# A change to a kernel

A Trainium2 kernel in Tile for eight cores. Each change is traced through the code before it is run; then its result is given, and at the end why.

## The inputs

From the reference program:

~~~python
kernel_name = 'mk_macaron_d1_jaxref_r8_4e8ae1'
~~~

The reference program's inputs, by name, type and shape, before any split over the cores:

~~~text
L0_attn_x: bfloat16 [4, 512, 128]
L0_attn_in_proj_w: bfloat16 [512, 128]
L0_attn_conv_w: bfloat16 [256, 1, 4]
L0_attn_conv_b: bfloat16 [256]
L0_attn_x_proj_w: bfloat16 [40, 256]
L0_attn_dt_proj_w: bfloat16 [256, 8]
L0_attn_dt_proj_b: bfloat16 [256]
L0_attn_A_log: bfloat16 [256, 16]
L0_attn_D: bfloat16 [256]
L0_attn_out_proj_w: bfloat16 [128, 256]
L0_ffn_gate_w: bfloat16 [8, 128]
L0_ffn_w1: bfloat16 [8, 512, 128]
L0_ffn_w2: bfloat16 [8, 128, 512]
L0_ffn_w3: bfloat16 [8, 512, 128]
~~~

## The kernel

This version passes the check below.

~~~python
from itertools import zip_longest
from concourse import mybir
import concourse.bass as bass
F32 = mybir.dt.float32
BF = mybir.dt.bfloat16
I32 = mybir.dt.int32
U32 = mybir.dt.uint32
AF = mybir.ActivationFunctionType
OP = mybir.AluOpType
AX = mybir.AxisListType
ET = mybir.EngineType
ALL8 = [list(range(8))]
def input_shard_spec():
    return {
        "L0_attn_x": (("core_a", "core_b"), "hbm", None),
        "L0_attn_A_log": ("hbm", None),
        "L0_attn_dt_proj_w": ("hbm", None),
        "L0_attn_dt_proj_b": ("hbm",),
        "L0_attn_D": ("hbm",),
    }
def weave(*gens):
    for _ in zip_longest(*gens):
        pass
def run(gen):
    for _ in gen:
        pass
def kernel(tc, ins, outs):
    nc = tc.nc
    ins = {k: v[(slice(None),) * len(v.shape)] for k, v in ins.items()}
    with tc.sbuf_pool(name="w", bufs=1) as wp, tc.sbuf_pool(name="a", bufs=1) as ap, \
            tc.sbuf_pool(name="d", bufs=3) as dp, tc.psum_pool(name="ps", bufs=1) as ps:
        with tc.manual_schedule(engines={ET.PE, ET.Activation, ET.DVE, ET.SP}):
            body(tc, nc, ins, outs, wp, ap, dp, ps)
def body(tc, nc, ins, outs, wp, ap, dp, ps):
    V, S, G, T = nc.vector, nc.scalar, nc.gpsimd, nc.tensor
    def pbank(tag="h", bufs=4, dt=F32, shape=(128, 512)):
        return ps.tile(list(shape), dt, name="ps_" + tag, tag=tag, bufs=bufs)
    def mbank(dt=F32, shape=(128, 512)):
        return pbank(tag="m", bufs=1, dt=dt, shape=shape)
    def ybank(shape=(128, 512)):
        return pbank(tag="y", bufs=1, shape=shape)
    def abank(shape=(128, 512)):
        return pbank(tag="acc", bufs=2, shape=shape)
    x_bf = ap.tile([128, 2, 128], BF, name="x_bf")
    gw = wp.tile([8, 128], BF, name="gw")
    w1T = wp.tile([128, 1, 4096], BF, name="w1T")
    w3T = wp.tile([128, 1, 4096], BF, name="w3T")
    w2T = wp.tile([128, 4, 1024], BF, name="w2T")
    w1f = ins["L0_ffn_w1"].rearrange("e f h -> (e f) h")
    w3f = ins["L0_ffn_w3"].rearrange("e f h -> (e f) h")
    w2f = ins["L0_ffn_w2"].rearrange("e h f -> (e h) f")
    alog = wp.tile([128, 16], BF, name="alog")
    ipn = wp.tile([128, 4, 128], BF, name="ipn")
    opn = wp.tile([128, 256], BF, name="opn")
    xpn = wp.tile([32, 256], BF, name="xpn")
    xp8 = wp.tile([8, 256], BF, name="xp8")
    dtw = wp.tile([128, 8], BF, name="dtw")
    cw = wp.tile([128, 2, 4], BF, name="cw")
    vec = wp.tile([128, 4], BF, name="vec")
    def ld1(dst, src, a, b):
        nc.sync.dma_start_transpose(out=dst[:, :, a * 512:b * 512], in_=src[a * 512:b * 512])
    def ld2(a, b):
        nc.sync.dma_start_transpose(out=w2T[:, :, a * 128:b * 128], in_=w2f[a * 128:b * 128])
    nc.sync.dma_start(out=x_bf[:], in_=ins["L0_attn_x"].rearrange("b (j p) c -> p (b j) c", p=128))
    nc.scalar.dma_start(out=gw[:], in_=ins["L0_ffn_gate_w"])
    nc.scalar.dma_start(out=alog[:], in_=ins["L0_attn_A_log"])
    ld1(w1T, w1f, 0, 2)
    ld1(w1T, w1f, 2, 5)
    nc.sync.dma_start(out=ipn[:], in_=ins["L0_attn_in_proj_w"].rearrange("(c p) h -> p c h", p=128))
    nc.sync.dma_start(out=cw[:], in_=ins["L0_attn_conv_w"].rearrange("(c p) o k -> p c (o k)", p=128))
    ld1(w1T, w1f, 5, 8)
    ld1(w3T, w3f, 0, 4)
    nc.sync.dma_start(out=dtw[:], in_=ins["L0_attn_dt_proj_w"])
    nc.sync.dma_start(out=xpn[:], in_=ins["L0_attn_x_proj_w"][8:40])
    nc.sync.dma_start(out=xp8[:], in_=ins["L0_attn_x_proj_w"][0:8])
    ld2(0, 4)
    nc.sync.dma_start(out=opn[:], in_=ins["L0_attn_out_proj_w"])
    nc.sync.dma_start(out=vec[:, 0:2], in_=ins["L0_attn_conv_b"].rearrange("(c p) -> p c", p=128))
    ld1(w3T, w3f, 4, 8)
    nc.sync.dma_start(out=vec[:, 2:3], in_=ins["L0_attn_dt_proj_b"].rearrange("(p o) -> p o", o=1))
    nc.sync.dma_start(out=vec[:, 3:4], in_=ins["L0_attn_D"].rearrange("(p o) -> p o", o=1))
    ld2(4, 6)
    ld2(6, 8)
    S.preload_act_table_set("natural_log_exp_and_others")
    eps_t = wp.tile([128, 1], F32, name="eps_t")
    V.memset(eps_t[:], 1e-5)
    ones = wp.tile([128, 1], BF, name="ones")
    V.memset(ones[:], 1.0)
    onesf = wp.tile([128, 1], F32, name="onesf")
    V.memset(onesf[:], 1.0)
    xin = ap.tile([128, 515], BF, name="xin")
    V.memset(xin[:, 0:3], 0.0)
    pid_v = V.partition_id()
    b2 = V.snap((pid_v // 2) * 2)
    half = V.snap(pid_v % 2)
    oth = V.snap(1 - half)
    vhs = (half, oth)
    idb = wp.tile([128, 128], BF, name="idb")
    idf = wp.tile([128, 128], F32, name="idf")
    G.affine_select(out=idf[:], in_=onesf[:].broadcast_to([128, 128]), compare_op=OP.is_equal, fill=0.0, base=0,
                    pattern=[[-1, 128]], channel_multiplier=1)
    V.tensor_copy(idb[:], idf[:])
    iota8 = wp.tile([128, 8], F32, name="iota8")
    G.iota(iota8[:], pattern=[[1, 8]], base=0, channel_multiplier=0, allow_small_or_imprecise_dtypes=True)
    def g_stats(xt, js, mv):
        st = dp.tile([128, 2, 6], F32, name="st", tag="st")
        for j in js:
            V.bn_stats(st[:, j, :], xt[:, j, :])
        yield
        for j in js:
            V.bn_aggr(mv[:, j, :], st[:, j, :])
        yield
    def g_rstd_dve(mv, r, js):
        jl = slice(js[0], js[-1] + 1)
        n = len(js)
        v = dp.tile([128, n, 1], F32, name="v", tag="v")
        V.tensor_scalar(v[:], mv[:, jl, 1:2], 1e-5, None, OP.add)
        yield
        yb = dp.tile([128, n, 1], I32, name="yb", tag="yb")
        V.tensor_scalar(yb[:], v[:].bitcast(I32), 1, None, OP.logical_shift_right)
        yield
        yi = dp.tile([128, n, 1], I32, name="yi", tag="yi")
        V.tensor_scalar(yi[:], yb[:], -1.0, 1597463007.0, OP.mult, OP.add)
        yield
        y = yi[:].bitcast(F32)
        for it in range(2):
            t1 = dp.tile([128, n, 1], F32, name="t1", tag="t1")
            V.scalar_tensor_tensor(t1[:], y, -0.5, y, OP.mult, OP.mult)
            yield
            t2 = dp.tile([128, n, 1], F32, name="t2", tag="t2")
            V.tensor_tensor(t2[:], t1[:], v[:], OP.mult)
            yield
            yn = r[:, jl, :] if it == 1 else dp.tile([128, n, 1], F32, name="yn", tag="yn")[:]
            V.scalar_tensor_tensor(yn, t2[:], 1.5, y, OP.add, OP.mult)
            y = yn
            yield
    def rstd_act(mv, r, js):
        jl = slice(js[0], js[-1] + 1)
        lv = dp.tile([128, len(js), 1], F32, name="lv", tag="lv")
        S.activation(lv[:], mv[:, jl, 1:2], AF.Ln, bias=eps_t[:])
        S.activation(r[:, jl, :], lv[:], AF.Exp, scale=-0.5)
    def apply_ln(out, xt, mv, r, j):
        V.tensor_scalar(out[:, j, :], xt[:, j, :], mv[:, j, 0:1], r[:, j, :], OP.subtract, OP.mult)
    class F:
        pass
    def ffn_state():
        f = F()
        f.mv = ap.tile([128, 2, 2], F32, name="mv", tag="mv", bufs=2)
        f.r = ap.tile([128, 2, 1], F32, name="r", tag="r", bufs=2)
        f.xn = ap.tile([128, 2, 128], F32, name="xn", tag="xn", bufs=2)
        f.xnT = ap.tile([128, 2, 128], BF, name="xnT", tag="xnT", bufs=2)
        f.xnTf = ap.tile([128, 2, 128], F32, name="xnTf", tag="xnTf", bufs=2)
        f.wt = ap.tile([128, 2, 8], F32, name="wt", tag="wt", bufs=2)
        f.wb = ap.tile([128, 2, 8], BF, name="wb", tag="wb", bufs=2)
        f.xw = ap.tile([128, 2, 8, 128], BF, name="xw", tag="xw")
        return f
    def transp(f, js):
        jl = slice(js[0], js[-1] + 1)
        pt = mbank(shape=(128, len(js), 128))
        for k, j in enumerate(js):
            T.transpose(pt[:, k, :], f.xn[:, j, :], idf[:])
        S.copy(f.xnT[:, jl, :], pt[:])
        V.tensor_copy(f.xnTf[:, jl, :], pt[:])
    def g_gate(f, js):
        n = len(js)
        jl = slice(js[0], js[-1] + 1)
        sp = mbank(shape=(128, n, 8))
        for k, j in enumerate(js):
            T.matmul(sp[:, k, :], f.xnTf[:, j, :], gT[:], start=True, stop=True)
        def tl(name, shape, dt=F32):
            return dp.tile([128] + list(shape), dt, name=name, tag="g_" + name, bufs=2)
        s = tl("s", (n, 8))
        V.tensor_copy(s[:], sp[:])
        yield
        top = tl("top", (n, 8))
        idx = tl("idx", (n, 8), U32)
        for k in range(n):
            V.max(top[:, k, :], s[:, k, :])
        yield
        for k in range(n):
            V.max_index(idx[:, k, :], top[:, k, :], s[:, k, :])
        SH = [128, n, 2, 8]
        tk = top[:, :, 0:2].unsqueeze(3).broadcast_to(SH)
        d = tl("d", (n, 2, 8))
        V.tensor_tensor(d[:], tk, top[:].unsqueeze(2).broadcast_to(SH), OP.subtract)
        yield
        ab = tl("ab", (n, 8))
        V.scalar_tensor_tensor(ab[:], top[:], -1.0, top[:], OP.mult, OP.max)
        th = tl("th", (n, 2, 8))
        S.activation(th[:], d[:], AF.Tanh, scale=0.5)
        yield
        idxf = tl("idxf", (n, 2))
        V.tensor_copy(idxf[:], idx[:, :, 0:2])
        fac = tl("fac", (n, 2, 8))
        V.tensor_tensor(fac[:], tk, ab[:].unsqueeze(2).broadcast_to(SH), OP.max)
        yield
        oh = tl("oh", (n, 2, 8))
        V.tensor_tensor(oh[:], iota8[:].unsqueeze(1).unsqueeze(1).broadcast_to(SH),
                        idxf[:].unsqueeze(3).broadcast_to(SH), OP.is_equal)
        keep = tl("keep", (n, 2, 8))
        V.scalar_tensor_tensor(keep[:], fac[:], 0.02, d[:], OP.mult, OP.is_ge)
        yield
        den = tl("den", (n, 2, 8))
        V.tensor_scalar(den[:], th[:], 1.0, -0.5, OP.add, OP.mult)
        V.memset(keep[:, :, 1, 0:1], 0.0)
        yield
        V.reciprocal(den[:], den[:])
        num = tl("num", (n, 2, 8))
        V.scalar_tensor_tensor(num[:], th[:], 1.0, keep[:], OP.subtract, OP.mult)
        yield
        ee = tl("ee", (n, 2, 8))
        V.tensor_tensor(ee[:], num[:], den[:], OP.mult)
        yield
        ssum = tl("ssum", (n, 2))
        V.tensor_reduce(ssum[:], ee[:], AX.X, OP.add)
        yield
        V.reciprocal(ssum[:], ssum[:])
        yield
        wk = tl("wk", (n, 2, 8))
        V.tensor_tensor(wk[:], oh[:], ssum[:].unsqueeze(3).broadcast_to(SH), OP.mult)
        yield
        V.tensor_tensor(f.wt[:, jl, :], wk[:, :, 0, :], wk[:, :, 1, :], OP.add)
        yield
        V.tensor_copy(f.wb[:, jl, :], f.wt[:, jl, :])
        yield
    def scale_x(f, j, e0):
        wps = pbank(shape=(128, 4, 128))
        for k in range(4):
            T.matmul(wps[:, k, :], f.wb[:, j, e0 + k:e0 + k + 1].broadcast_to([128, 128]), idb[:], start=True, stop=True)
        V.tensor_tensor(f.xw[:, j, e0:e0 + 4, :], wps[:], f.xnT[:, j, :].unsqueeze(1).broadcast_to([128, 4, 128]), OP.mult)
    def unit_h1(f, e, j):
        h1 = pbank()
        for c in range(4):
            T.matmul(h1[:, c * 128:(c + 1) * 128], w1T[:, 0, e * 512 + c * 128:e * 512 + (c + 1) * 128],
                     f.xnT[:, j, :], start=True, stop=True)
        s1 = ap.tile([128, 512], BF, name="s1", tag="s1", bufs=16)
        S.activation(s1[:], h1[:], AF.Silu)
        return s1
    def unit_h3(e, rhs, s1, on_pool):
        h3 = pbank()
        for c in range(4):
            T.matmul(h3[:, c * 128:(c + 1) * 128], w3T[:, 0, e * 512 + c * 128:e * 512 + (c + 1) * 128],
                     rhs, start=True, stop=True)
        hh = ap.tile([128, 512], BF, name="hh", tag="hh", bufs=8)
        if on_pool:
            t3 = dp.tile([128, 512], BF, name="t3", tag="t3")
            S.copy(t3[:], h3[:])
            G.tensor_tensor(hh[:], t3[:], s1[:], OP.mult)
        else:
            V.tensor_tensor(hh[:], h3[:], s1[:], OP.mult)
        return hh
    def unit_y(e, hh, y, start, stop):
        for c in range(4):
            T.matmul(y, hh[:, c * 128:(c + 1) * 128], w2T[:, c, e * 128:(e + 1) * 128],
                     start=start and c == 0, stop=stop and c == 3)
    class YQueue:
        def __init__(self):
            self.q, self.t, self.n = [], 0, {}
        def push(self, lag, key, e, hh, y, total):
            self.q.append((self.t + lag, key, e, hh, y, total))
        def tick(self, flush=False):
            self.t += 1
            for it in [i for i in self.q if flush or i[0] <= self.t]:
                self.q.remove(it)
                _, key, e, hh, y, total = it
                k = self.n.get(key, 0)
                self.n[key] = k + 1
                unit_y(e, hh, y, k == 0, k == total - 1)
    f = ffn_state()
    run(g_stats(x_bf, (0, 1), f.mv))
    rstd_act(f.mv, f.r, (0, 1))
    An = wp.tile([128, 16], F32, name="An")
    S.activation(An[:], alog[:], AF.Exp)
    gps = mbank(dt=BF, shape=(128, 8))
    T.transpose(gps[:], gw[:], idb[:8, :8])
    gT = wp.tile([128, 8], F32, name="gT")
    V.tensor_copy(gT[:], gps[:])
    for j in range(2):
        apply_ln(f.xn, x_bf, f.mv, f.r, j)
    transp(f, (0, 1))
    Ab = wp.tile([128, 16], BF, name="Ab")
    V.tensor_scalar(Ab[:], An[:], -1.0, None, OP.mult)
    R = wp.tile([128, 16, 8, 16], BF, name="R")
    RA = wp.tile([128, 16, 8, 16], BF, name="RA")
    for dst, src in ((R, ones[:].unsqueeze(1).broadcast_to([128, 128, 16])),
                     (RA, Ab[:].unsqueeze(1).broadcast_to([128, 128, 16]))):
        G.affine_select(out=dst[:].rearrange("p i a s -> p (i a) s"), in_=src, compare_op=OP.is_equal, fill=0.0, base=0,
                        pattern=[[-1, 128], [0, 16]], channel_multiplier=1)
    E0 = wp.tile([128, 248], BF, name="E0")
    G.affine_select(out=E0[:], in_=ones[:].broadcast_to([128, 248]), compare_op=OP.is_ge, fill=0.0, base=16 * 120,
                    pattern=[[-16, 248]], channel_multiplier=1)
    last_g = G.affine_select(out=E0[:], in_=E0[:], compare_op=OP.is_ge, fill=0.0, base=15 - 16 * 120,
                             pattern=[[16, 248]], channel_multiplier=-1)
    vecf = wp.tile([128, 4], F32, name="vecf")
    cwo = wp.tile([128, 2, 4], F32, name="cwo")
    wcn = wp.tile([128, 2, 4, 128], BF, name="wcn")
    ipz = wp.tile([128, 1, 128], BF, name="ipz")
    wc = wp.tile([128, 2, 4, 128], BF, name="wc")
    wz = wp.tile([128, 128], BF, name="wz")
    opT = wp.tile([128, 2, 128], BF, name="opT")
    xpT = wp.tile([128, 2, 32], BF, name="xpT")
    wB = wp.tile([128, 2, 8, 16], BF, name="wB")
    wC = wp.tile([128, 2, 8, 16], BF, name="wC")
    dtwT = wp.tile([8, 128], BF, name="dtwT")
    wdt = wp.tile([128, 2, 128], BF, name="wdt")
    dD = wp.tile([128, 128], BF, name="dD")
    def g_prep1():
        V.tensor_copy(ipz[:], ipn[:, bass.ds(half + 2, 1), :])
        for c in range(2):
            V.tensor_copy(cwo[:, c:c + 1, :], cw[:, bass.ds(vhs[c], 1), :])
        yield
        for c in range(2):
            for k in range(4):
                V.tensor_scalar(wcn[:, c:c + 1, k, :], ipn[:, bass.ds(vhs[c], 1), :], cwo[:, c, k:k + 1], None, OP.mult)
                if k % 2:
                    yield
    def g_prep2():
        for c in range(2):
            tp = mbank(dt=BF)
            for k in range(4):
                T.transpose(tp[:, k * 128:(k + 1) * 128], wcn[:, c, k, :], idb[:])
            V.tensor_copy(wc[:, c].rearrange("p k f -> p (k f)"), tp[:])
            yield
        tp = mbank(dt=BF, shape=(128, 3, 128))
        T.transpose(tp[:, 0], ipz[:, 0, :], idb[:])
        V.tensor_copy(wz[:], tp[:, 0])
        yield
        tp = mbank(dt=BF, shape=(128, 2, 32))
        for c in range(2):
            T.transpose(tp[:, c], xpn[:, c * 128:(c + 1) * 128], idb[:32, :32])
        V.tensor_copy(xpT[:], tp[:])
        yield
        dps = mbank(dt=BF, shape=(8, 128))
        T.transpose(dps[:], dtw[:], idb[:])
        V.tensor_copy(dtwT[:], dps[:])
        yield
        for c in range(2):
            V.tensor_copy(wB[:, c], xpT[:, bass.ds(vhs[c], 1), 0:16].broadcast_to([128, 8, 16]))
            V.tensor_copy(wC[:, c], xpT[:, bass.ds(vhs[c], 1), 16:32].broadcast_to([128, 8, 16]))
        yield
        wps2 = mbank(shape=(128, 2, 128))
        for c in range(2):
            T.matmul(wps2[:, c, :], xp8[:, c * 128:(c + 1) * 128], dtwT[:], start=True, stop=True)
        for c in range(2):
            V.tensor_copy(wdt[:, c:c + 1, :], wps2[:, bass.ds(vhs[c], 1), :])
        yield
        tp = mbank(dt=BF, shape=(128, 2, 128))
        for c in range(2):
            T.transpose(tp[:, c], opn[:, c * 128:(c + 1) * 128], idb[:])
        V.tensor_copy(opT[:], tp[:])
        yield
        for c in range(2):
            V.tensor_copy(vecf[:, c:c + 1], vec[:, bass.ds(vhs[c], 1)])
        V.tensor_copy(vecf[:, 2:4], vec[:, 2:4])
        V.tensor_scalar(dD[:], idb[:], vecf[:, 3:4], None, OP.mult)
        yield
    x1 = ap.tile([128, 2, 128], F32, name="x1")
    units = [(e, j) for e in range(8) for j in range(2)]
    s1 = {}
    def g_h1(us):
        for e, j in us:
            s1[e, j] = unit_h1(f, e, j)
            yield
    gg, gp = g_gate(f, (0, 1)), g_prep1()
    s1[0, 0] = unit_h1(f, 0, 0)
    next(gg)
    s1[0, 1] = unit_h1(f, 0, 1)
    next(gg)
    s1[1, 0] = unit_h1(f, 1, 0)
    next(gg)
    s1[1, 1] = unit_h1(f, 1, 1)
    weave(gg, gp, g_h1(units[4:10]))
    for e0 in (0, 4):
        for j in range(2):
            scale_x(f, j, e0)
    weave(g_h1(units[10:16]), g_prep2())
    ya = abank((128, 2, 128)), abank((128, 2, 128))
    yq = YQueue()
    for n, (e, j) in enumerate(units):
        on_pool = n % 3 == 1
        hh = unit_h3(e, f.xw[:, j, e, :], s1[e, j], on_pool)
        yq.push(5 if on_pool else 2, j, e, hh, ya[j][:, 0], 8)
        yq.tick()
    yq.tick(flush=True)
    tc.hold_ready_signals(ALL8, last_g.ins)
    for j in range(2):
        V.tensor_tensor(x1[:, j, :], ya[j][:, 0], x_bf[:, j, :], OP.add)
    xn2 = ap.tile([128, 2, 128], BF, name="xn2")
    mine = ap.tile([128, 2, 128], BF, name="mine")
    every = ap.tile([128, 2, 8, 128], BF, name="every")
    def exchange(pairs, after):
        with tc.collective(replica_groups=ALL8, shared_outs=[d for d, _ in pairs], sems=len(pairs)) as cc:
            ns = []
            for q, (dst, src) in enumerate(pairs):
                ns.append(cc.remote_dma_broadcast_einops(dst, src, remote_sem=cc.sems[q], repeat="R p f -> S p R f"))
            for q, (dst, src) in enumerate(pairs):
                cc.wait_inc(cc.sems[q], ns[q], acquire=[dst])
                after(q)
    def warm(src, n):
        wpst = ybank()
        for _ in range(n):
            T.matmul(wpst[:], idb[:], src, start=True, stop=True)
    S.preload_act_table_set("natural_log_exp_and_others")
    mv2 = ap.tile([128, 2, 2], F32, name="mv", tag="mv", bufs=2)
    r2 = ap.tile([128, 2, 1], F32, name="r", tag="r", bufs=2)
    run(g_stats(x1, (0, 1), mv2))
    rstd_act(mv2, r2, (0, 1))
    S.preload_act_table_set("silu_and_others")
    pt2 = mbank(dt=BF, shape=(128, 2, 128))
    for j in range(2):
        apply_ln(xn2, x1, mv2, r2, j)
        T.transpose(pt2[:, j], xn2[:, j, :], idb[:])
    V.tensor_copy(mine[:], pt2[:])
    def put_xin(j):
        V.tensor_copy(xin[:, 3:515].rearrange("p (r j t) -> p r j t", r=2, j=2)[:, :, j, :],
                      every[:, j, bass.ds(b2, 2), :])
    warm(mine[:].rearrange("p j t -> p (j t)").unsqueeze(1).broadcast_to([128, 2, 256]), 5)
    exchange([(every[:, j], mine[:, j, :]) for j in range(2)], put_xin)
    u = ap.tile([128, 2, 512], BF, name="u")
    sz = ap.tile([128, 512], BF, name="sz")
    dt_ = ap.tile([128, 512], BF, name="dt_")
    dtu = ap.tile([128, 512], BF, name="dtu")
    Br = ap.tile([128, 512], BF, name="Br")
    Cr = ap.tile([128, 512], BF, name="Cr")
    yg = ap.tile([128, 2, 2, 128], BF, name="yg")
    zp = pbank()
    T.matmul(zp[:], wz[:], xin[:, 3:515], start=True, stop=True)
    S.activation(sz[:], zp[:], AF.Silu)
    for c in range(2):
        up = pbank()
        for k in range(4):
            T.matmul(up[:], wc[:, c, k, :], xin[:, k:k + 512], start=(k == 0), stop=(k == 3))
        S.activation(u[:, c, :], up[:], AF.Silu, bias=vecf[:, c:c + 1])
    dtp, bps, cps, yp = pbank(), pbank(), ybank(), abank()
    for c in range(2):
        for p_, w_ in ((dtp, wdt[:, c, :]), (bps, wB[:, c].rearrange("p a b -> p (a b)")),
                       (cps, wC[:, c].rearrange("p a b -> p (a b)"))):
            T.matmul(p_[:], w_, u[:, c, :], start=(c == 0), stop=(c == 1))
    S.activation(dt_[:], dtp[:], AF.Softplus, bias=vecf[:, 2:3])
    V.tensor_copy(Br[:], bps[:])
    V.tensor_tensor(dtu[:], dt_[:], u[:, 0, :], OP.mult)
    V.tensor_copy(Cr[:], cps[:])
    T.matmul(yp[:], dD[:], u[:, 0, :], start=True, stop=False)
    with tc.manual_schedule(engines={ET.Pool}):
        dBs, hss, dAs = {}, {}, {}
        ON_POOL = (3, 6, 9, 12)
        pend = []
        def hc(i):
            hC = dp.tile([128, 512], BF, name="hC", tag="hC", bufs=4)
            if i in ON_POOL:
                G.tensor_tensor(hC[:], hss[i][:], Cr[:], OP.mult)
                pend.append((i + 5, i, hC))
            else:
                V.tensor_tensor(hC[:], hss[i][:], Cr[:], OP.mult)
                pend.append((i + 3, i, hC))
        nmm = 0
        for i in range(22):
            if i < 16:
                p1 = pbank()
                T.matmul(p1[:], RA[:, i].rearrange("p a b -> p (a b)"), dt_[:], start=True, stop=True)
                p2 = pbank()
                T.matmul(p2[:], R[:, i].rearrange("p a b -> p (a b)"), dtu[:], start=True, stop=True)
                dA = dp.tile([128, 512], F32, name="dA", tag="dA", bufs=5)
                dAs[i] = dA
                dB = dp.tile([128, 512], BF, name="dB", tag="dB", bufs=5)
                dBs[i] = dB
                S.activation(dA[:], p1[:], AF.Exp)
                if i == 0:
                    V.tensor_tensor(dB[:], p2[:], Br[:], OP.mult)
                else:
                    dx = dp.tile([128, 512], BF, name="dx", tag="dx", bufs=4)
                    S.copy(dx[:], p2[:])
                    G.tensor_tensor(dB[:], dx[:], Br[:], OP.mult)
            if 1 <= i <= 16:
                hs = dp.tile([128, 512], BF, name="hs", tag="hs", bufs=6)
                V.tensor_tensor_scan(hs[:], dAs[i - 1][:], dBs[i - 1][:], 0.0, OP.mult, OP.add)
                hss[i - 1] = hs
            if i >= 2 and i - 2 < 16 and i - 2 not in ON_POOL:
                hc(i - 2)
            if i >= 4 and i - 4 in ON_POOL:
                hc(i - 4)
            for it in [q for q in pend if q[0] <= i]:
                pend.remove(it)
                nmm += 1
                T.matmul(yp[:], E0[:, 120 - 8 * it[1]:248 - 8 * it[1]], it[2][:], start=False, stop=(nmm == 16))
    assert nmm == 16
    for j in range(2):
        V.tensor_tensor(yg[:, j], yp[:].rearrange("p (r j t) -> p r j t", r=2, j=2)[:, :, j, :],
                        sz[:].rearrange("p (r j t) -> p r j t", r=2, j=2)[:, :, j, :], OP.mult)
    yall = ap.tile([128, 2, 8, 256], BF, name="yall")
    yo = ap.tile([128, 2, 2, 128], BF, name="yo")
    x2 = ap.tile([128, 2, 128], F32, name="x2")
    x3 = ap.tile([128, 2, 128], BF, name="x3")
    f = ffn_state()
    warm(yg[:].rearrange("p j r t -> p (j r t)"), 7)
    def out_proj(j):
        V.tensor_copy(yo[:, j].unsqueeze(2), yall[:, j, bass.ds(b2, 2), :].rearrange("p c (r t) -> p c r t", r=2)[:, :, bass.ds(half, 1), :])
        op_ = pbank(shape=(128, 128))
        for c in range(2):
            T.matmul(op_[:], yo[:, j, c, :], opT[:, c, :], start=(c == 0), stop=(c == 1))
        V.tensor_tensor(x2[:, j, :], op_[:], x1[:, j, :], OP.add)
        if j == 0:
            run(g_stats(x2, (0,), f.mv))
            rstd_act(f.mv, f.r, (0,))
            S.preload_act_table_set("silu_and_others")
            apply_ln(f.xn, x2, f.mv, f.r, 0)
            transp(f, (0,))
            s1[0, 0] = unit_h1(f, 0, 0)
            s1[1, 0] = unit_h1(f, 1, 0)
    exchange([(yall[:, j], yg[:, j].rearrange("p r t -> p (r t)")) for j in range(2)], out_proj)
    fin = ap.tile([128, 2, 8, 128], BF, name="fin")
    ov = outs[0][:, :, :].rearrange("b (h j p) c -> j p (b h) c", j=2, h=2)
    NPOST = 4
    yq = YQueue()
    ypost = ybank((128, 4, 128))
    def post_unit(e, on_pool):
        hh = unit_h3(e, f.xnT[:, 0, :], s1[e, 0], on_pool)
        yq.push(5 if on_pool else 2, ("p", e), e, hh, ypost[:, e], 1)
        yq.tick()
    def g_ln1():
        yield from g_stats(x2, (1,), f.mv)
        yield from g_rstd_dve(f.mv, f.r, (1,))
        apply_ln(f.xn, x2, f.mv, f.r, 1)
        yield
    def g_units():
        post_unit(0, False)
        s1[2, 0] = unit_h1(f, 2, 0)
        yield
        yield
        post_unit(1, True)
        s1[3, 0] = unit_h1(f, 3, 0)
        yield
        yield
        post_unit(2, False)
        s1[4, 0] = unit_h1(f, 4, 0)
        yield
        yield
        post_unit(3, True)
        s1[5, 0] = unit_h1(f, 5, 0)
        yield
        yield
        s1[6, 0] = unit_h1(f, 6, 0)
        yield
        yield
        s1[7, 0] = unit_h1(f, 7, 0)
    weave(g_gate(f, (0,)), g_ln1(), g_units())
    yq.tick(flush=True)
    transp(f, (1,))
    scale_x(f, 0, 4)
    for e in range(NPOST):
        V.scalar_tensor_tensor(x2[:, 0, :], ypost[:, e], f.wt[:, 0, e:e + 1], x2[:, 0, :], OP.mult, OP.add)
    ya = abank((128, 128))
    def g_units0():
        for e in range(NPOST, 8):
            on_pool = e in (5, 7)
            s1[e - NPOST, 1] = unit_h1(f, e - NPOST, 1)
            hh = unit_h3(e, f.xw[:, 0, e, :], s1[e, 0], on_pool)
            yq.push(5 if on_pool else 2, 0, e, hh, ya[:], 8 - NPOST)
            yq.tick()
            yield
            yield
            yield
    weave(g_units0(), g_gate(f, (1,)))
    scale_x(f, 1, 0)
    scale_x(f, 1, 4)
    def finish(j, y):
        V.tensor_tensor(x3[:, j, :], y, x2[:, j, :], OP.add)
        def store(q):
            nc.sync.dma_start(out=ov[j], in_=fin[:, j])
        exchange([(fin[:, j], x3[:, j, :])], store)
    yb = abank((128, 128))
    order = [0, 1, 2, 3, 4, 5, 6, 7]
    for n, e in enumerate(order):
        if e + 4 < 8:
            s1[e + 4, 1] = unit_h1(f, e + 4, 1)
        on_pool = n in (0, 2, 4)
        hh = unit_h3(e, f.xw[:, 1, e, :], s1[e, 1], on_pool)
        yq.push(4 if on_pool else 2, 1, e, hh, yb[:], 8)
        yq.tick()
        if n == 2:
            for it in [q for q in yq.q if q[1] == 0]:
                yq.q.remove(it)
                k = yq.n.get(0, 0)
                yq.n[0] = k + 1
                unit_y(it[2], it[3], it[4], k == 0, k == 8 - NPOST - 1)
            finish(0, ya[:])
    yq.tick(flush=True)
    finish(1, yb[:])
~~~

## The check

Each version is built for the chip and then run in the instruction-level simulator with its race detector on. The run must end, and the outputs must be finite and agree with the reference within bounds. A version can fail by a data race, a semaphore race, a deadlock, NaN or inf, wrong values, a read of memory that it has not written, or a refusal by the build. The simulator fills memory that was never written with NaN and refuses most reads of bytes that still belong to an earlier tile. Tile gives a tile its slot at its first write; tiles of one tag take their slots in the order in which the code first writes them, while other ready work may be reordered; a deadlock over slots is found when the kernel is built.

## Change 1, to the kernel above

~~~diff
--- before.py
+++ after.py
@@ -65,22 +65,23 @@
     nc.scalar.dma_start(out=gw[:], in_=ins["L0_ffn_gate_w"])
     nc.scalar.dma_start(out=alog[:], in_=ins["L0_attn_A_log"])
     ld1(w1T, w1f, 0, 2)
-    ld1(w1T, w1f, 2, 5)
     nc.sync.dma_start(out=ipn[:], in_=ins["L0_attn_in_proj_w"].rearrange("(c p) h -> p c h", p=128))
     nc.sync.dma_start(out=cw[:], in_=ins["L0_attn_conv_w"].rearrange("(c p) o k -> p c (o k)", p=128))
-    ld1(w1T, w1f, 5, 8)
-    ld1(w3T, w3f, 0, 4)
+    ld1(w3T, w3f, 0, 2)
+    ld1(w1T, w1f, 2, 5)
+    ld2(0, 2)
+    ld1(w3T, w3f, 2, 5)
     nc.sync.dma_start(out=dtw[:], in_=ins["L0_attn_dt_proj_w"])
     nc.sync.dma_start(out=xpn[:], in_=ins["L0_attn_x_proj_w"][8:40])
     nc.sync.dma_start(out=xp8[:], in_=ins["L0_attn_x_proj_w"][0:8])
-    ld2(0, 4)
+    ld1(w1T, w1f, 5, 8)
+    ld2(2, 5)
     nc.sync.dma_start(out=opn[:], in_=ins["L0_attn_out_proj_w"])
     nc.sync.dma_start(out=vec[:, 0:2], in_=ins["L0_attn_conv_b"].rearrange("(c p) -> p c", p=128))
-    ld1(w3T, w3f, 4, 8)
+    ld1(w3T, w3f, 5, 8)
     nc.sync.dma_start(out=vec[:, 2:3], in_=ins["L0_attn_dt_proj_b"].rearrange("(p o) -> p o", o=1))
     nc.sync.dma_start(out=vec[:, 3:4], in_=ins["L0_attn_D"].rearrange("(p o) -> p o", o=1))
-    ld2(4, 6)
-    ld2(6, 8)
+    ld2(5, 8)
     S.preload_act_table_set("natural_log_exp_and_others")
     eps_t = wp.tile([128, 1], F32, name="eps_t")
     V.memset(eps_t[:], 1e-5)
@@ -223,11 +224,11 @@
         yield
         V.tensor_copy(f.wb[:, jl, :], f.wt[:, jl, :])
         yield
-    def scale_x(f, j, e0):
-        wps = pbank(shape=(128, 4, 128))
-        for k in range(4):
+    def scale_x(f, j, e0, n):
+        wps = mbank(shape=(128, n, 128))
+        for k in range(n):
             T.matmul(wps[:, k, :], f.wb[:, j, e0 + k:e0 + k + 1].broadcast_to([128, 128]), idb[:], start=True, stop=True)
-        V.tensor_tensor(f.xw[:, j, e0:e0 + 4, :], wps[:], f.xnT[:, j, :].unsqueeze(1).broadcast_to([128, 4, 128]), OP.mult)
+        V.tensor_tensor(f.xw[:, j, e0:e0 + n, :], wps[:], f.xnT[:, j, :].unsqueeze(1).broadcast_to([128, n, 128]), OP.mult)
     def unit_h1(f, e, j):
         h1 = pbank()
         for c in range(4):
@@ -266,18 +267,26 @@
                 k = self.n.get(key, 0)
                 self.n[key] = k + 1
                 unit_y(e, hh, y, k == 0, k == total - 1)
+    def warm(src, n):
+        wpst = ybank()
+        for _ in range(n):
+            T.matmul(wpst[:], idb[:], src, start=True, stop=True)
+    idb4 = idb[:].unsqueeze(1).broadcast_to([128, 4, 128])
     f = ffn_state()
     run(g_stats(x_bf, (0, 1), f.mv))
     rstd_act(f.mv, f.r, (0, 1))
     An = wp.tile([128, 16], F32, name="An")
     S.activation(An[:], alog[:], AF.Exp)
+    S.preload_act_table_set("silu_and_others")
     gps = mbank(dt=BF, shape=(128, 8))
     T.transpose(gps[:], gw[:], idb[:8, :8])
+    warm(idb4, 5)
     gT = wp.tile([128, 8], F32, name="gT")
     V.tensor_copy(gT[:], gps[:])
     for j in range(2):
         apply_ln(f.xn, x_bf, f.mv, f.r, j)
     transp(f, (0, 1))
+    warm(idb4, 1)
     Ab = wp.tile([128, 16], BF, name="Ab")
     V.tensor_scalar(Ab[:], An[:], -1.0, None, OP.mult)
     R = wp.tile([128, 16, 8, 16], BF, name="R")
@@ -354,37 +363,83 @@
         V.tensor_copy(vecf[:, 2:4], vec[:, 2:4])
         V.tensor_scalar(dD[:], idb[:], vecf[:, 3:4], None, OP.mult)
         yield
+    def g_ffn(f, resid, out, post, pre, pool_set, fill=None):
+        s1, hh, yq = {}, {}, YQueue()
+        gg = g_gate(f, (0, 1))
+        next(gg)
+        ypost = ybank((128, 4, 128))
+        acc = ap.tile([128, 2, 128], F32, name="acc", tag="facc")
+        def chain():
+            yield
+            if fill is not None:
+                yield from fill
+            yield from gg
+        def first():
+            for p in (post[:2], post[2:]):
+                for u_ in p:
+                    s1[u_] = unit_h1(f, *u_)
+                    yield
+                    yield
+                for u_ in p:
+                    hh[u_] = unit_h3(u_[0], f.xnT[:, u_[1], :], s1[u_], True)
+                    yield
+                    yield
+        nxt = [u_ for grp in pre for u_ in grp[0]]
+        for u_ in nxt[:0]:
+            pass
+        weave(chain(), first())
+        for u_ in pre[0][0][:4]:
+            s1[u_] = unit_h1(f, *u_)
+        for n, u_ in enumerate(post):
+            unit_y(u_[0], hh[u_], ypost[:, n], True, True)
+        for j, e0, n in pre[0][1]:
+            scale_x(f, j, e0, n)
+        for u_ in pre[0][0][4:]:
+            s1[u_] = unit_h1(f, *u_)
+        have = set()
+        for n, (e, j) in enumerate(post):
+            src = acc if j in have else resid
+            have.add(j)
+            V.scalar_tensor_tensor(acc[:, j, :], ypost[:, n], f.wt[:, j, e:e + 1], src[:, j, :], OP.mult, OP.add)
+        base = [acc if j in have else resid for j in range(2)]
+        ya = {}
+        cnt = {j: sum(1 for u_ in nxt if u_[1] == j) for j in range(2)}
+        done = set()
+        k = 0
+        for gi, (grp, sc) in enumerate(pre):
+            ahead = pre[gi + 1][0] if gi + 1 < len(pre) else []
+            asc = pre[gi + 1][1] if gi + 1 < len(pre) else []
+            for n, (e, j) in enumerate(grp):
+                if j not in ya:
+                    ya[j] = abank((128, 128))
+                on_pool = k in pool_set
+                h = unit_h3(e, f.xw[:, j, e, :], s1[e, j], on_pool)
+                yq.push(4 if on_pool else 2, j, e, h, ya[j][:], cnt[j])
+                yq.tick()
+                if n < len(ahead):
+                    s1[ahead[n]] = unit_h1(f, *ahead[n])
+                k += 1
+                for q in range(2):
+                    if q not in done and yq.n.get(q, 0) == cnt[q]:
+                        done.add(q)
+                        V.tensor_tensor(out[:, q, :], ya[q][:], base[q][:, q, :], OP.add)
+                        yield q
+            for u_ in ahead[len(grp):]:
+                s1[u_] = unit_h1(f, *u_)
+            for j, e0, n in asc:
+                scale_x(f, j, e0, n)
+        yq.tick(flush=True)
+        for q in range(2):
+            if q not in done:
+                V.tensor_tensor(out[:, q, :], ya[q][:], base[q][:, q, :], OP.add)
+                yield q
     x1 = ap.tile([128, 2, 128], F32, name="x1")
-    units = [(e, j) for e in range(8) for j in range(2)]
-    s1 = {}
-    def g_h1(us):
-        for e, j in us:
-            s1[e, j] = unit_h1(f, e, j)
-            yield
-    gg, gp = g_gate(f, (0, 1)), g_prep1()
-    s1[0, 0] = unit_h1(f, 0, 0)
-    next(gg)
-    s1[0, 1] = unit_h1(f, 0, 1)
-    next(gg)
-    s1[1, 0] = unit_h1(f, 1, 0)
-    next(gg)
-    s1[1, 1] = unit_h1(f, 1, 1)
-    weave(gg, gp, g_h1(units[4:10]))
-    for e0 in (0, 4):
-        for j in range(2):
-            scale_x(f, j, e0)
-    weave(g_h1(units[10:16]), g_prep2())
-    ya = abank((128, 2, 128)), abank((128, 2, 128))
-    yq = YQueue()
-    for n, (e, j) in enumerate(units):
-        on_pool = n % 3 == 1
-        hh = unit_h3(e, f.xw[:, j, e, :], s1[e, j], on_pool)
-        yq.push(5 if on_pool else 2, j, e, hh, ya[j][:, 0], 8)
-        yq.tick()
-    yq.tick(flush=True)
+    grp = lambda a, b: [(e, j) for e in range(a, b) for j in range(2)]
+    for q in g_ffn(f, x_bf, x1, grp(0, 2),
+                   [(grp(2, 5), [(0, 2, 3), (1, 2, 3)]), (grp(5, 8), [(0, 5, 3), (1, 5, 3)])],
+                   (1, 4, 7, 9), g_prep1()):
+        pass
     tc.hold_ready_signals(ALL8, last_g.ins)
-    for j in range(2):
-        V.tensor_tensor(x1[:, j, :], ya[j][:, 0], x_bf[:, j, :], OP.add)
     xn2 = ap.tile([128, 2, 128], BF, name="xn2")
     mine = ap.tile([128, 2, 128], BF, name="mine")
     every = ap.tile([128, 2, 8, 128], BF, name="every")
@@ -396,10 +451,6 @@
             for q, (dst, src) in enumerate(pairs):
                 cc.wait_inc(cc.sems[q], ns[q], acquire=[dst])
                 after(q)
-    def warm(src, n):
-        wpst = ybank()
-        for _ in range(n):
-            T.matmul(wpst[:], idb[:], src, start=True, stop=True)
     S.preload_act_table_set("natural_log_exp_and_others")
     mv2 = ap.tile([128, 2, 2], F32, name="mv", tag="mv", bufs=2)
     r2 = ap.tile([128, 2, 1], F32, name="r", tag="r", bufs=2)
@@ -414,7 +465,8 @@
     def put_xin(j):
         V.tensor_copy(xin[:, 3:515].rearrange("p (r j t) -> p r j t", r=2, j=2)[:, :, j, :],
                       every[:, j, bass.ds(b2, 2), :])
-    warm(mine[:].rearrange("p j t -> p (j t)").unsqueeze(1).broadcast_to([128, 2, 256]), 5)
+    run(g_prep2())
+    warm(mine[:].rearrange("p j t -> p (j t)").unsqueeze(1).broadcast_to([128, 2, 256]), 4)
     exchange([(every[:, j], mine[:, j, :]) for j in range(2)], put_xin)
     u = ap.tile([128, 2, 512], BF, name="u")
     sz = ap.tile([128, 512], BF, name="sz")
@@ -441,44 +493,46 @@
     V.tensor_tensor(dtu[:], dt_[:], u[:, 0, :], OP.mult)
     V.tensor_copy(Cr[:], cps[:])
     T.matmul(yp[:], dD[:], u[:, 0, :], start=True, stop=False)
+    S.preload_act_table_set("natural_log_exp_and_others")
     with tc.manual_schedule(engines={ET.Pool}):
         dBs, hss, dAs = {}, {}, {}
-        ON_POOL = (3, 6, 9, 12)
+        ON_POOL = (3, 6, 9)
         pend = []
         def hc(i):
-            hC = dp.tile([128, 512], BF, name="hC", tag="hC", bufs=4)
+            hC = dp.tile([128, 512], BF, name="hC", tag="hC", bufs=8)
             if i in ON_POOL:
                 G.tensor_tensor(hC[:], hss[i][:], Cr[:], OP.mult)
-                pend.append((i + 5, i, hC))
+                pend.append((i + 10, i, hC))
             else:
                 V.tensor_tensor(hC[:], hss[i][:], Cr[:], OP.mult)
-                pend.append((i + 3, i, hC))
+                pend.append((i + 6, i, hC))
         nmm = 0
-        for i in range(22):
+        for i in range(24):
             if i < 16:
                 p1 = pbank()
                 T.matmul(p1[:], RA[:, i].rearrange("p a b -> p (a b)"), dt_[:], start=True, stop=True)
+                warm(dt_[:], 1)
                 p2 = pbank()
                 T.matmul(p2[:], R[:, i].rearrange("p a b -> p (a b)"), dtu[:], start=True, stop=True)
-                dA = dp.tile([128, 512], F32, name="dA", tag="dA", bufs=5)
+                dA = dp.tile([128, 512], F32, name="dA", tag="dA", bufs=8)
                 dAs[i] = dA
-                dB = dp.tile([128, 512], BF, name="dB", tag="dB", bufs=5)
+                dB = dp.tile([128, 512], BF, name="dB", tag="dB", bufs=8)
                 dBs[i] = dB
                 S.activation(dA[:], p1[:], AF.Exp)
                 if i == 0:
                     V.tensor_tensor(dB[:], p2[:], Br[:], OP.mult)
                 else:
-                    dx = dp.tile([128, 512], BF, name="dx", tag="dx", bufs=4)
+                    dx = dp.tile([128, 512], BF, name="dx", tag="dx", bufs=6)
                     S.copy(dx[:], p2[:])
                     G.tensor_tensor(dB[:], dx[:], Br[:], OP.mult)
             if 1 <= i <= 16:
-                hs = dp.tile([128, 512], BF, name="hs", tag="hs", bufs=6)
+                hs = dp.tile([128, 512], BF, name="hs", tag="hs", bufs=8)
                 V.tensor_tensor_scan(hs[:], dAs[i - 1][:], dBs[i - 1][:], 0.0, OP.mult, OP.add)
                 hss[i - 1] = hs
             if i >= 2 and i - 2 < 16 and i - 2 not in ON_POOL:
                 hc(i - 2)
-            if i >= 4 and i - 4 in ON_POOL:
-                hc(i - 4)
+            if i >= 6 and i - 6 in ON_POOL:
+                hc(i - 6)
             for it in [q for q in pend if q[0] <= i]:
                 pend.remove(it)
                 nmm += 1
@@ -492,97 +546,29 @@
     x2 = ap.tile([128, 2, 128], F32, name="x2")
     x3 = ap.tile([128, 2, 128], BF, name="x3")
     f = ffn_state()
-    warm(yg[:].rearrange("p j r t -> p (j r t)"), 7)
+    ygf = yg[:].rearrange("p j r t -> p (j r t)")
+    warm(ygf, 5)
     def out_proj(j):
         V.tensor_copy(yo[:, j].unsqueeze(2), yall[:, j, bass.ds(b2, 2), :].rearrange("p c (r t) -> p c r t", r=2)[:, :, bass.ds(half, 1), :])
         op_ = pbank(shape=(128, 128))
         for c in range(2):
             T.matmul(op_[:], yo[:, j, c, :], opT[:, c, :], start=(c == 0), stop=(c == 1))
         V.tensor_tensor(x2[:, j, :], op_[:], x1[:, j, :], OP.add)
+        run(g_stats(x2, (j,), f.mv))
         if j == 0:
-            run(g_stats(x2, (0,), f.mv))
-            rstd_act(f.mv, f.r, (0,))
-            S.preload_act_table_set("silu_and_others")
-            apply_ln(f.xn, x2, f.mv, f.r, 0)
-            transp(f, (0,))
-            s1[0, 0] = unit_h1(f, 0, 0)
-            s1[1, 0] = unit_h1(f, 1, 0)
+            warm(ygf, 2)
     exchange([(yall[:, j], yg[:, j].rearrange("p r t -> p (r t)")) for j in range(2)], out_proj)
+    warm(ygf, 4)
+    rstd_act(f.mv, f.r, (0, 1))
+    S.preload_act_table_set("silu_and_others")
+    for j in range(2):
+        apply_ln(f.xn, x2, f.mv, f.r, j)
+    transp(f, (0, 1))
+    warm(ygf, 1)
     fin = ap.tile([128, 2, 8, 128], BF, name="fin")
     ov = outs[0][:, :, :].rearrange("b (h j p) c -> j p (b h) c", j=2, h=2)
-    NPOST = 4
-    yq = YQueue()
-    ypost = ybank((128, 4, 128))
-    def post_unit(e, on_pool):
-        hh = unit_h3(e, f.xnT[:, 0, :], s1[e, 0], on_pool)
-        yq.push(5 if on_pool else 2, ("p", e), e, hh, ypost[:, e], 1)
-        yq.tick()
-    def g_ln1():
-        yield from g_stats(x2, (1,), f.mv)
-        yield from g_rstd_dve(f.mv, f.r, (1,))
-        apply_ln(f.xn, x2, f.mv, f.r, 1)
-        yield
-    def g_units():
-        post_unit(0, False)
-        s1[2, 0] = unit_h1(f, 2, 0)
-        yield
-        yield
-        post_unit(1, True)
-        s1[3, 0] = unit_h1(f, 3, 0)
-        yield
-        yield
-        post_unit(2, False)
-        s1[4, 0] = unit_h1(f, 4, 0)
-        yield
-        yield
-        post_unit(3, True)
-        s1[5, 0] = unit_h1(f, 5, 0)
-        yield
-        yield
-        s1[6, 0] = unit_h1(f, 6, 0)
-        yield
-        yield
-        s1[7, 0] = unit_h1(f, 7, 0)
-    weave(g_gate(f, (0,)), g_ln1(), g_units())
-    yq.tick(flush=True)
-    transp(f, (1,))
-    scale_x(f, 0, 4)
-    for e in range(NPOST):
-        V.scalar_tensor_tensor(x2[:, 0, :], ypost[:, e], f.wt[:, 0, e:e + 1], x2[:, 0, :], OP.mult, OP.add)
-    ya = abank((128, 128))
-    def g_units0():
-        for e in range(NPOST, 8):
-            on_pool = e in (5, 7)
-            s1[e - NPOST, 1] = unit_h1(f, e - NPOST, 1)
-            hh = unit_h3(e, f.xw[:, 0, e, :], s1[e, 0], on_pool)
-            yq.push(5 if on_pool else 2, 0, e, hh, ya[:], 8 - NPOST)
-            yq.tick()
-            yield
-            yield
-            yield
-    weave(g_units0(), g_gate(f, (1,)))
-    scale_x(f, 1, 0)
-    scale_x(f, 1, 4)
-    def finish(j, y):
-        V.tensor_tensor(x3[:, j, :], y, x2[:, j, :], OP.add)
+    col = lambda j, a, b: [(e, j) for e in range(a, b)]
+    for j in g_ffn(f, x2, x3, col(0, 0, 4), [(col(0, 4, 8), [(0, 4, 4)]), (col(1, 0, 8), [(1, 0, 4), (1, 4, 4)])], (1, 4, 7, 9)):
         def store(q):
             nc.sync.dma_start(out=ov[j], in_=fin[:, j])
         exchange([(fin[:, j], x3[:, j, :])], store)
-    yb = abank((128, 128))
-    order = [0, 1, 2, 3, 4, 5, 6, 7]
-    for n, e in enumerate(order):
-        if e + 4 < 8:
-            s1[e + 4, 1] = unit_h1(f, e + 4, 1)
-        on_pool = n in (0, 2, 4)
-        hh = unit_h3(e, f.xw[:, 1, e, :], s1[e, 1], on_pool)
-        yq.push(4 if on_pool else 2, 1, e, hh, yb[:], 8)
-        yq.tick()
-        if n == 2:
-            for it in [q for q in yq.q if q[1] == 0]:
-                yq.q.remove(it)
-                k = yq.n.get(0, 0)
-                yq.n[0] = k + 1
-                unit_y(it[2], it[3], it[4], k == 0, k == 8 - NPOST - 1)
-            finish(0, ya[:])
-    yq.tick(flush=True)
-    finish(1, yb[:])
~~~

### Trace

1. Hunks in order.
 - Loads: `ld1`/`ld2` pieces re-cut and reordered on the SP queue (w1T, w3T, w2T).
 - `scale_x`: gains `n`, moves from tag `h` to tag `m`.
 - `warm` moves up; `idb4`; new `warm(idb4, 5)`, `warm(idb4, 1)` on tag `y`; a silu preload.
 - New `g_ffn`: tags `y`, `acc`, `m`, `h`, `s1`, `hh`, `t3`, new `facc`. The old first FFN and the x1 adds go.
 - `run(g_prep2())` moves after the `mine` copy.
 - Scan: `warm(dt_[:], 1)`, deeper `dA`, `dB`, `dx`, `hs`, `hC`, new lags, `range(24)`, three Pool indices, a table preload.
 - After the scan: LN for both j together; the second FFN through `g_ffn`.

2. Loads. Is every weight column still written? w1T: 0-2, 2-5, 5-8. w3T: 0-2, 2-5, 5-8. w2T: 0-2, 2-5, 5-8. All 8 experts are covered once each. A three-expert w2 piece is 384 rows by 512, into `w2T[:, :, 256:640]`, shape [128, 4, 384]; 384 is a multiple of 16 and the dtype is 2-byte. All transposes stay on the SP queue, so the corruption the Trainium skill describes between two transposing streams does not arise. Every small load keeps its line.

3. PSUM space: `h` 4, `m` 1, `y` 1, `acc` 2 make 8 banks. `scale_x` with n=4 needs 4*128*4 = 2048 bytes, one bank; with n=3, 1536. `ypost` (128,4,128) is one bank.

4. `warm(idb4, 5)`. The moving operand is [128,4,128] with a zero step, 512 columns, against `wpst[:]` of 512; the earlier call used [128,2,256] against the same output. `idb` was written by `V.tensor_copy(idb[:], idf[:])`. `wpst` has no reader, so its release hangs only on PE. A PE wait on a later instruction is impossible here.

5. `m` bank chain at the start: gps is transposed, then copied by DVE to gT; pt is transposed and read by ACT and DVE; sp is written and read by `V.tensor_copy(s[:], sp[:])`. `next(gg)` runs exactly that far. The next `m` user is `scale_x`, after `weave`. `g_prep1` uses no PSUM. Each new writer waits for readers that stand earlier in program order.

6. Does the gate finish before `scale_x` reads `f.wb`? `chain` yields once, then runs `fill`, then `yield from gg`; `zip_longest` runs until both generators end. So wb and wt are written, and so are ipz, cwo and wcn by `g_prep1`.

7. First FFN by hand. `post` = (0,0),(0,1),(1,0),(1,1). `first()` writes s1 for two, then hh for two, twice: 4 hh live out of 8. t3 has 3 slots; the fourth `S.copy` waits for the first Pool multiply, whose s1 came earlier from ACT. Pool's pending `affine_select`s need only `ones` and Ab, both earlier on DVE. No circle.
 Then four h1 units, four `unit_y` into ypost, `scale_x` (0,2,3) and (1,2,3), two more h1. s1 live is at most 10 of 16.

8. ypost: four groups in one bank, each with `start` on its c==0. Could one `first_mm` damage another group? They run one after another and each is closed before the next; the Trainium skill says `first_mm` clears bits, not data. The four DVE reads come after all four groups in code, and the same-bank dependency makes them wait.

9. acc: n=0 takes `resid` for j=0, n=1 for j=1, n=2 and n=3 take acc in place. One PSUM tensor and one SBUF tensor per instruction, plus a [128,1] scalar. Both halves are written before `base` is read.

10. Main loop, first FFN, cnt = 6 and 6. k=0 (2,0) is due at t=2; k=1 (2,1) on Pool is due at 5; k=2 (3,0) is due at 4. `start` goes by `yq.n`, so execution order sets it. Group 0 reads xw e=2..4; `scale_x` for 5..7 follows it, before group 1 reads. `ahead` has 6 for 6 units, so no s1 is missing. The last units run at the flush; then x1 is written for whichever q is not done. ya[0] and ya[1] use separate `acc` banks.

11. Second FFN, cnt = 4 and 8. `post` is (0..3, 0). Group 0: k0 due 2, k1 (Pool) 5, k2 4, k3 5. Ahead units (0,1)..(3,1) are made inside, (4,1)..(7,1) after, then `scale_x` (1,0,4) and (1,4,4). At k=4 the tick reaches t=5, `yq.n[0]` becomes 4, x3[0] is written from acc, and the exchange follows. `base[1]` is x2, since `have` is {0}. k=9, on Pool, and the rest finish in the flush. hh live stays below 8. x3[1] is written before its exchange.

12. Slots across calls. `facc` has one slot; its second tile is first written after the x1 adds. xw likewise. `acc` order is ya0, ya1, yp, ya0, ya1, with each earlier reader already in program order. mv: f, mv2, second f; the first f's readers precede.

13. `run(g_prep2())` stands after `V.tensor_copy(mine[:], pt2[:])`, so its `m` tiles wait on that copy. Outside `g_prep2` its products wc, wz, wdt, vecf and dD are read only after the exchange; opT in `out_proj`. All are written first.

14. Scan lags. A DVE `hc(a)` runs at trip a+2, its matmul at a+6; a Pool one at a+6 and a+10. Trip 9: `hc(7)` on DVE, `hc(3)` on Pool, then matmul for 3 at 13. Last: a=15, made at 17, due 21, inside `range(24)`. nmm ends at 16 and a=15 carries `stop`.
 hC slots: over the five trips 12..16, five DVE and two Pool tiles make 7 of 8. hs(a) is last read at a+6; hs(a+8) is written at a+9. dA and dB are read one trip later. No slot waits on a later instruction.

15. `warm(dt_[:], 1)` uses `y` after cps. Its PE write waits for `V.tensor_copy(Cr[:], cps[:])`, which stands before the loop and needs only earlier matmuls. It does not touch yp's bank, so yp's open accumulation keeps its bits.

16. SBUF. dp grows by 6+3+2+2+4 = 17 KiB, facc by 1 KiB. Rough total: wp 44, ap 64, dp 53, near 161 KiB against about 208.

17. Names. The outer `s1`, `units`, `g_h1`, `NPOST` and `finish` are gone, with no remaining reader; `out_proj` no longer uses s1. Inside `g_ffn`, `grp` is a local and shadows the outer lambda harmlessly. `f.mv` is filled for both j by `out_proj` before `rstd_act(f.mv, f.r, (0, 1))`. Softplus stands before the new table preload; Exp and Ln follow it.

18. Weighing. No slot circle, missing write or bank clash was found. The riskiest access is the deferred `E0` matmul on hC with longer lags; 7 live tiles of `bufs=8` close it. What stays unseen is the builder's placement of Pool work outside the inner schedule. The forecast is a pass.

Verdict before the run: it passes the check (chance of passing: 85 in 100).

### Result

The version passed the check.

## Why change 1 passed

A near version deadlocked:

~~~text
concourse.bass_interp.DeadlockException: Deadlock detected!
Tile ps_acc_515 (needed by I-516, InstMatmult from kernel.py::230) is waiting for a slot of tag 'acc' of pool 'ps' (bufs=2); all of that tag's slots are held by ps_acc_409, ps_acc_424.
If the tiles on a line above must be live at the same time, raise bufs= for their tag or give some of them another tag.
Core 0, ins I-517, InstMatmult from kernel.py::230 deadlocked waiting for instruction I-516, InstMatmult from kernel.py::230 to start in instruction I-517
Core 0, ins I-518, InstMatmult from kernel.py::230 deadlocked waiting for instruction I-516, InstMatmult from kernel.py::230 to start in instruction I-518
[cut]
~~~

From that version to this one:

~~~diff
--- before.py
+++ after.py
@@ -226,5 +226,5 @@
         yield
     def scale_x(f, j, e0, n):
-        wps = abank((128, n, 128))
+        wps = mbank(shape=(128, n, 128))
         for k in range(n):
             T.matmul(wps[:, k, :], f.wb[:, j, e0 + k:e0 + k + 1].broadcast_to([128, 128]), idb[:], start=True, stop=True)
~~~

The place most likely to break is the second round of `scale_x` in the first FFN. In group 0, the first writes of the two tiles from `ya[j] = abank((128, 128))` take both `acc` slots, one per j. Each is released only after `V.tensor_tensor(out[:, q, :], ya[q][:], base[q][:, q, :], OP.add)`, which needs all six units of that j, those of group 1 included. Group 1's `unit_h3` reads `f.xw[:, j, e, :]` for e = 5..7, which `scale_x(f, j, e0, n)` writes at the end of group 0.

With `wps = mbank(shape=(128, n, 128))` that write needs the `m` slot. Its earlier users, gps, pt, sp and the first `scale_x` tiles, all have readers standing earlier in the code, so the slot comes free.

The near version had `wps = abank((128, n, 128))`. Its message says ps_acc_515, needed by I-516 at kernel.py::230, waits for a slot of `acc`, both held by ps_acc_409 and ps_acc_424. Counted from the hunk header, line 230 is the `T.matmul` of `scale_x`. The holders are likely ya[0] and ya[1]; the message does not print their lines. The scaled input then waits for sums that need that input.

The rule, from the message: a tile waits while other tiles hold all slots of its tag.

On a chip. No chip run of this version is shown, and a pass in the simulator leaves that open.

The trace in hindsight. The forecast was right. Steps 3, 5, 10 and 12 carry it: `scale_x` sits on `m`, whose readers stand earlier, and the `acc` order holds no `wps`. No step asked what `scale_x` would meet while both ya tiles are open, and step 18 named the hC lags as the riskiest access instead, so the central risk was closed only in part.

Step 11 is false in "k=9, on Pool, and the rest finish in the flush": k=10 is pushed at t=10 with lag 2, is due at 12 and runs in the tick of trip k=11; only k=9 and k=11, both due at 13, are left.

Step 16's pool totals are rough. The pass settles step 18's doubt about Pool placement for the simulator.

To carry over. When a helper that feeds an open accumulation takes a PSUM tile, check that its tag is not one whose slots are all held by accumulators whose last matmuls need the helper's output.
